# Halving the LSTM block from 16 to 8 timesteps, with the output-layer steps moved earlier and the PE filler matmuls recounted

A Trainium2 kernel in raw Bass, reviewed for correctness before it was run.

## The reference

~~~python
import numpy as np
import jax
import jax.numpy as jnp
def _softmax(x, axis=-1):
    return jax.nn.softmax(x, axis=axis)
def _gelu(x):
    return jax.nn.gelu(x, approximate=True)
def _silu(x):
    return jax.nn.silu(x)
def _sigmoid(x):
    return jax.nn.sigmoid(x)
def _layernorm(x, axis=-1, eps=1e-05):
    m = jnp.mean(x, axis=axis, keepdims=True)
    v = jnp.var(x, axis=axis, keepdims=True)
    return (x - m) / jnp.sqrt(v + eps)
def _scatter_add(tgt, idx, src, axis=0):
    return tgt.at[idx].add(src)
def _segment_sum(src, seg, n):
    return jax.ops.segment_sum(src, seg, n)
kernel_name = 'mk_cond_resid_d2_seqx_r4_0dcb30'
def setup_inputs(seed: int=0):
    np.random.seed(seed)
    _w = jnp.asarray
    def _rec_inputs():
        import jax
        import jax.numpy as jnp
        _rk = jax.random.key(seed)
        x = -0.000125 + 0.9999 * jax.random.normal(jax.random.fold_in(_rk, 1), (2, 1024, 256), jnp.float32)
        _lenS = 1024 - jax.random.randint(jax.random.fold_in(_rk, 7), (2,), 0, max(1, 1024 // 4) + 1, jnp.int32)
        _lenS2 = 1024 - jax.random.randint(jax.random.fold_in(_rk, 8), (2,), 0, max(1, 1024 // 4) + 1, jnp.int32)
        cond_1024 = -0.00493535 + 1.00056 * jax.random.normal(jax.random.fold_in(_rk, 11), (2, 256), jnp.float32)
        return (x, cond_1024)
    x, cond_1024 = _rec_inputs()
    def _L0_cond_setup():
        import jax, jax.numpy as jnp
        import numpy as np
        N, T, D, H = (64, 128, 256, 256)
        def lstm_scan(x, h0, Wx, Wh, b):
            xW = jnp.einsum('ntd,dg->ntg', x, Wx) + b
            Hdim = h0.shape[1]
            c0 = jnp.zeros_like(h0)
            def step(carry, xw_t):
                prev_h, prev_c = carry
                a = xw_t + prev_h @ Wh
                i = jax.nn.sigmoid(a[:, :Hdim])
                f = jax.nn.sigmoid(a[:, Hdim:2 * Hdim])
                o = jax.nn.sigmoid(a[:, 2 * Hdim:3 * Hdim])
                g = jnp.tanh(a[:, 3 * Hdim:])
                next_c = f * prev_c + i * g
                next_h = o * jnp.tanh(next_c)
                return ((next_h, next_c), next_h)
            _, hs = jax.lax.scan(step, (h0, c0), jnp.swapaxes(xW, 0, 1))
            return jnp.swapaxes(hs, 0, 1)
        key = jax.random.key(seed)
        k1, k2, k3, k4 = jax.random.split(key, 4)
        x = jax.random.normal(k1, (N, T, D), dtype=jnp.float32)
        h0 = jax.random.normal(k2, (N, H), dtype=jnp.float32)
        Wx = jax.random.normal(k3, (D, 4 * H), dtype=jnp.float32) / np.sqrt(D)
        Wh = jax.random.normal(k4, (H, 4 * H), dtype=jnp.float32) / np.sqrt(H)
        b = jnp.zeros((4 * H,), dtype=jnp.float32)
        return {'x': x, 'h0': h0, 'Wx': Wx, 'Wh': Wh, 'b': b}
    _L0_cond_all = _L0_cond_setup()
    _L0_cond_in = {k: v for k, v in _L0_cond_all.items() if k in ('Wx', 'Wh', 'b')}
    del _L0_cond_all
    def _L1_cond_setup():
        import jax, jax.numpy as jnp
        import numpy as np
        IN_FEATURES = 256
        OUT_FEATURES = 256
        BATCH = 32
        SEQ = 256
        EPS = 1e-08
        key = jax.random.key(seed)
        k1, k2, k3 = jax.random.split(key, 3)
        Efou = jax.random.normal(k1, (BATCH, SEQ, IN_FEATURES), dtype=jnp.float32)
        y = jax.random.normal(k2, (BATCH, IN_FEATURES), dtype=jnp.float32)
        weight = jax.random.normal(k3, (IN_FEATURES, OUT_FEATURES), dtype=jnp.float32)
        return {'Efou': Efou, 'y': y, 'weight': weight}
    _L1_cond_all = _L1_cond_setup()
    _L1_cond_in = {k: v for k, v in _L1_cond_all.items() if k in ('weight',)}
    del _L1_cond_all
    return {'x': x, 'cond_1024': cond_1024, 'L0_cond_Wx': _L0_cond_in['Wx'], 'L0_cond_Wh': _L0_cond_in['Wh'], 'L0_cond_b': _L0_cond_in['b'], 'L1_cond_weight': _L1_cond_in['weight']}
def reference(x, cond_1024, L0_cond_Wx, L0_cond_Wh, L0_cond_b, L1_cond_weight):
    import jax
    import jax.numpy as jnp
    def _L0_cond_ref(x, h0, Wx, Wh, b):
        import jax, jax.numpy as jnp
        import numpy as np
        N, T, D, H = (64, 128, 256, 256)
        def lstm_scan(x, h0, Wx, Wh, b):
            xW = jnp.einsum('ntd,dg->ntg', x, Wx) + b
            Hdim = h0.shape[1]
            c0 = jnp.zeros_like(h0)
            def step(carry, xw_t):
                prev_h, prev_c = carry
                a = xw_t + prev_h @ Wh
                i = jax.nn.sigmoid(a[:, :Hdim])
                f = jax.nn.sigmoid(a[:, Hdim:2 * Hdim])
                o = jax.nn.sigmoid(a[:, 2 * Hdim:3 * Hdim])
                g = jnp.tanh(a[:, 3 * Hdim:])
                next_c = f * prev_c + i * g
                next_h = o * jnp.tanh(next_c)
                return ((next_h, next_c), next_h)
            _, hs = jax.lax.scan(step, (h0, c0), jnp.swapaxes(xW, 0, 1))
            return jnp.swapaxes(hs, 0, 1)
        return lstm_scan(x, h0, Wx, Wh, b)
    def _L1_cond_ref(Efou, y, weight):
        import jax, jax.numpy as jnp
        import numpy as np
        IN_FEATURES = 256
        OUT_FEATURES = 256
        BATCH = 32
        SEQ = 256
        EPS = 1e-08
        scale = 1.0 / np.sqrt(np.float32(weight.shape[0]))
        ys = y * scale
        d = jax.lax.rsqrt(jnp.einsum('bi,io->bo', ys * ys, weight * weight) + EPS)
        out = jnp.einsum('bsi,io->bso', Efou * ys[:, None, :], weight) * d[:, None, :]
        return out
    x = x + _L0_cond_ref(x, cond_1024, L0_cond_Wx, L0_cond_Wh, L0_cond_b)
    x = x + _L1_cond_ref(x, cond_1024, L1_cond_weight)
    return x
_drawn_inputs = setup_inputs
def setup_inputs(seed=0):
    import zlib
    import numpy as np
    out = dict(_drawn_inputs(seed))
    spreads = {'L0_cond_b': (0.0, 0.1)}
    factors = {}
    for name, (base, spread) in spreads.items():
        noise = np.random.default_rng([zlib.crc32(name.encode()), seed]).standard_normal(out[name].shape)
        drawn = base * np.exp(spread * noise) if base else spread * noise
        out[name] = jnp.asarray(drawn.astype(out[name].dtype))
    for name, factor in factors.items():
        out[name] = (out[name] * factor).astype(out[name].dtype)
    return out
~~~

## The kernel before

This version passed the check below.

~~~python
import concourse.bass as bass
from concourse import mybir
from contextlib import ExitStack
P = 128
F32 = mybir.dt.float32
ACT = mybir.ActivationFunctionType
ALU = mybir.AluOpType
def build(nc, x, cond, Wx, Wh, b, w, out):
    B, SEQ, D = x.shape
    K = D // P
    TD = 1
    G = 4
    Q = P // G
    T = Q // B // TD
    ROWS = T * B
    SETS = 2
    NB = 4
    BODY = NB * T
    R = BODY
    NBODY = SEQ // BODY
    I_, F_, O_, G_ = range(G)
    NU, NF = 3 * B, 2 * B
    NT = NU + NF + B
    SEL = ([(3 * bb + 1, G_, bb) for bb in range(B)] + [(3 * bb + 2, I_, bb) for bb in range(B)]
           + [(NU + 2 * bb + 1, F_, bb) for bb in range(B)] + [(NU + NF + bb, O_, bb) for bb in range(B)])
    CW, C0 = 16, 3
    XSTEP = 1
    YSTEPS = list(range(4, 10))
    YDONE = YSTEPS[-1] + 1
    WARM = 2
    XS = 64
    TM = 64
    HC = 2 * K
    ctx = ExitStack()
    with ctx:
        def sb(name, shape):
            return ctx.enter_context(nc.sbuf_tensor(name, shape, F32))
        def sem(name):
            return ctx.enter_context(nc.semaphore(name))
        wx_sb = sb("wx_sb", [P, K, G * D])
        wh_sb = sb("wh_sb", [P, K, G * D])
        bias_sb = sb("bias_sb", [P, G * D])
        ready = sb("ready", [P, HC])
        ones = sb("ones", [P, Q])
        ident = sb("ident", [P, P])
        sel = sb("sel", [P, T, NT])
        xin = sb("xin", [P, D])
        xT = sb("xT", [P, K, SEQ + R, B])
        xblk = sb("xblk", [P, SETS, K, T, B])
        hst = sb("hst", [P, SETS, K, T * (Q + B)])
        xn = sb("xn", [P, K, B, R])
        gates = sb("gates", [P, K, P])
        ucst = sb("ucst", [P, NU])
        cell = sb("cell", [P, K, CW])
        tanhc = sb("tanhc", [P, K, B])
        condT = sb("condT", [P, K, B])
        ysq = sb("ysq", [P, K, B])
        yscale = sb("yscale", [P, K, B])
        w_sb = sb("w_sb", [P, K, D])
        wsq = sb("wsq", [P, K, D])
        dm = sb("dm", [P, B, D])
        wmod = sb("wmod", [P, B, K, D])
        ores = sb("ores", [P, NBODY + 1, D])
        pA = [[ctx.enter_context(nc.psum_tensor(f"pA{s}{j}", [P, 512], F32)) for j in range(K)] for s in range(SETS)]
        pT = [ctx.enter_context(nc.psum_tensor(f"pT{j}", [P, 512], F32)) for j in range(K)]
        pX = [ctx.enter_context(nc.psum_tensor(f"pX{s}", [P, 512], F32)) for s in range(2)]
        s_wx, s_wh, s_b, s_c, s_w, s_out = (sem(n) for n in ("s_wx", "s_wh", "s_b", "s_c", "s_w", "s_out"))
        s_x = sem("s_x")
        s_ms, s_id, s_xT, s_xTc, s_scale, s_setup = (sem(n) for n in ("s_ms", "s_id", "s_xT", "s_xTc", "s_scale", "s_setup"))
        s_xb, s_fill, s_hcopied = (sem(n) for n in ("s_xb", "s_fill", "s_hcopied"))
        s_a = [sem(f"s_a{j}") for j in range(K)]
        s_sa = [sem(f"s_sa{j}") for j in range(K)]
        s_t = [sem(f"s_t{j}") for j in range(K)]
        s_u = [sem(f"s_u{j}") for j in range(K)]
        s_cell = [sem(f"s_cell{j}") for j in range(K)]
        s_kept = [sem(f"s_kept{j}") for j in range(K)]
        s_th = [sem(f"s_th{j}") for j in range(K)]
        s_h = [sem(f"s_h{j}") for j in range(K)]
        s_ysq, s_dmp, s_sqrt, s_dm, s_wm, s_xn, s_y, s_yc, s_yd = (
            sem(n) for n in ("s_ysq", "s_dmp", "s_sqrt", "s_dm", "s_wm", "s_xn", "s_y", "s_yc", "s_yd"))
        block = ctx.enter_context(nc.Block())
        def chunk(q, j):
            return slice(q * D + j * P, q * D + (j + 1) * P)
        def hcols(ls, j):
            blk, t = divmod(ls, T)
            return hst[:, blk % SETS, j, (Q + B) * t:(Q + B) * t + B]
        @block.sync
        def _(sp):
            def load(body):
                for bb in range(B):
                    sp.dma_start(xin[bb * R:(bb + 1) * R, :], x[bb, bass.ds(body * R, R), :]).then_inc(s_x, 16)
            def store(body):
                for bb in range(B):
                    sp.dma_start(out[bb, bass.ds(body * R, R), :],
                                 ores[bb * R:(bb + 1) * R, bass.ds(body + 1, 1), :].rearrange("p o d -> p (o d)")).then_inc(s_out, 16)
            load(0)
            sp.dma_start(w_sb[:, :, :], w.rearrange("(k p) o -> p k o", p=P)).then_inc(s_w, 16)
            sp.dma_start(wx_sb[:, :, :], Wx.rearrange("(k p) g -> p k g", p=P)).then_inc(s_wx, 16)
            for body in (1, 2):
                sp.wait_ge(s_xT, K * body)
                load(body)
            with sp.Fori(1, NBODY - 2) as it:
                sp.wait_ge(s_xT, it * K + 2 * K)
                load(it + 2)
                sp.wait_ge(s_yc, it + 1)
                store(it - 1)
            sp.wait_ge(s_xT, NBODY * K)
            load(NBODY - 1)
            for body in range(NBODY - 3, NBODY):
                sp.wait_ge(s_yc, body + 2)
                store(body)
            sp.wait_ge(s_out, 16 * B * NBODY)
        @block.gpsimd
        def _(pool):
            pool.memset(ident[:, :], 0.0).then_inc(s_ms, 1)
            pool.wait_ge(s_ms, 1)
            pool.affine_select(out=ident[:, :], in_=ident[:, :], compare_op=ALU.not_equal, fill=1.0,
                               base=0, pattern=[[-1, P]], channel_multiplier=1).then_inc(s_id, 1)
            for n in range(HC):
                pool.memset(ready[:, n:n + 1], 0.0).then_inc(s_hcopied, 1)
            pool.wait_ge(s_xTc, K)
            pool.tensor_copy(xblk[:, 0, :, :, :], xT[:, :, 0:T, :]).then_inc(s_xb, 1)
            with pool.Fori(0, NBODY) as it:
                for n in range(NB):
                    st = n % SETS
                    blk = it * NB + n
                    pool.wait_ge(s_fill, blk + 1)
                    pool.wait_ge(s_hcopied, blk * HC + HC)
                    if n == NB - 1:
                        pool.wait_ge(s_xTc, it * K + 2 * K)
                    pool.tensor_copy(xblk[:, 1 - st, :, :, :], xT[:, :, bass.ds((it * NB + (n + 1)) * T, T), :]).then_inc(s_xb, 1)
                    for j in range(K):
                        pool.wait_ge(s_h[j], (it * NB + (n + 1)) * T + 1)
                    if n == 0:
                        pool.wait_ge(s_y, it + 1)
                    for j in range(K):
                        diag = [hst[:, m, j, :].rearrange("p (t c) -> p t c", c=Q + B)[:, :, 0:B] for m in range(SETS)]
                        xnj = xn[:, j, :, n * T:(n + 1) * T].rearrange("p b t -> p t b")
                        pool.tensor_tensor(xnj[:, 0:T - 1, :], xblk[:, st, j, 0:T - 1, :],
                                           diag[st][:, 1:T, :], ALU.add).then_inc(s_hcopied, 1)
                        pool.tensor_tensor(xnj[:, T - 1:T, :], xblk[:, st, j, T - 1:T, :],
                                           diag[1 - st][:, 0:1, :], ALU.add).then_inc(s_hcopied, 1)
        @block.scalar
        def _(act):
            for bb in range(B):
                act.dma_start(condT[:, :, bb], cond[bb, :].rearrange("(k p) -> p k", p=P),
                              allow_slow_non_contiguous=True).then_inc(s_c, 16)
            act.wait_ge(s_setup, 1)
            act.dma_start(bias_sb[0:1, :], b.rearrange("(a n) -> a n", a=1)).then_inc(s_b, 16)
            act.dma_start(wh_sb[:, :, :], Wh.rearrange("(k p) g -> p k g", p=P)).then_inc(s_wh, 16)
            act.wait_ge(s_dmp, 1)
            act.activation(dm[:, :, :], pX[0][:, :].rearrange("p (b d) -> p b d", b=B), ACT.Sqrt).then_inc(s_sqrt, 1)
            def result(slot):
                act.wait_ge(s_y, slot + 1)
                act.activation(ores[:, bass.ds(slot, 1), :].rearrange("p o d -> p (o d)"), pX[0][:, 0:D], ACT.Copy).then_inc(s_yc, 1)
            with act.Fori(0, NBODY) as it:
                i = it * BODY
                for ls in range(BODY):
                    st, t = divmod(ls, T)
                    st %= SETS
                    for j in range(K):
                        act.wait_ge(s_a[j], i + (ls + 1))
                        for lo in range(0, P, TM):
                            act.activation(gates[:, j, lo:lo + TM], pA[st][j][:, lo:lo + TM], ACT.Sigmoid).then_inc(s_sa[j], 1)
                    for j in range(K):
                        act.wait_ge(s_cell[j], i + (ls + 1))
                        act.activation(tanhc[:, j, :], pT[j][:, NT + 1:NT + NF:2], ACT.Tanh, scale=2.0).then_inc(s_th[j], 1)
                    if ls == YDONE:
                        result(it)
            result(NBODY)
        @block.tensor
        def _(pe):
            def transposes(k):
                pe.transpose(pX[1][:, k * P:(k + 1) * P], xin[:, k * P:(k + 1) * P], ident[:, :]).then_inc(s_xT, 1)
            pe.wait_ge(s_id, 1)
            pe.wait_ge(s_x, 16 * B)
            for k in range(K):
                transposes(k)
            pe.wait_ge(s_ysq, 1)
            for bb in range(B):
                for k in range(K):
                    last = pe.matmul(pX[0][:, bb * D:(bb + 1) * D], ysq[:, k, bb:bb + 1].broadcast_to([P, P]), wsq[:, k, :],
                                     start=(k == 0), stop=(k == K - 1))
            last.then_inc(s_dmp, 1)
            def fill(st, j, part):
                for q in range(G):
                    d = pA[st][j][q * Q:(q + 1) * Q, 0:P]
                    if part > 0:
                        d = pA[st][j][q * Q:q * Q + ROWS, 0:P]
                    if part == 0:
                        last = pe.matmul(d, ones[:, :], bias_sb[:, chunk(q, j)], start=True, stop=False, skip_group_check=True)
                    else:
                        last = pe.matmul(d, xblk[:, st, part - 1, :, :], wx_sb[:, part - 1, chunk(q, j)], start=False,
                                         stop=False, skip_group_check=True)
                return last
            FILLS = [(j, part) for j in range(K) for part in range(1 + K)]
            def rec(st, t, j, k, lo=0, hi=P):
                M = B * (t + 1)
                for q in range(G):
                    last = pe.matmul(pA[st][j][q * Q:q * Q + M, lo:hi], hst[:, st, k, Q * t:Q * t + M],
                                     wh_sb[:, k, q * D + j * P + lo:q * D + j * P + hi],
                                     start=False, stop=True, skip_group_check=True)
                return last
            pe.wait_ge(s_scale, 3)
            pe.wait_ge(s_xb, 1)
            for j, part in FILLS:
                last = fill(0, j, part)
            last.then_inc(s_fill, 1)
            LAYER = ([(k, wmod, lo) for k in range(K) for lo in range(0, D, P)] + [(k, ident, k * P) for k in range(K)])
            def layer(n):
                k, what, lo = LAYER[n]
                for bb in range(B):
                    rhs = ident[:, :] if what is ident else wmod[:, bb, k, lo:lo + P]
                    last = pe.matmul(pX[0][bb * R:(bb + 1) * R, lo:lo + P], xn[:, k, bb, :], rhs, start=(n == 0),
                                     stop=(n == len(LAYER) - 1), skip_group_check=True)
                if n == len(LAYER) - 1:
                    last.then_inc(s_y, 1)
            with pe.Fori(0, NBODY) as it:
                i = it * BODY
                for ls in range(BODY):
                    blk, t = divmod(ls, T)
                    st = blk % SETS
                    pe.wait_ge(s_h[0], i + (ls + 1))
                    rec(st, t, 0, 0)
                    rec(st, t, 1, 0, 0, XS)
                    pe.wait_ge(s_h[1], i + (ls + 1))
                    rec(st, t, 0, 1).then_inc(s_a[0], 1)
                    rec(st, t, 1, 0, XS, P)
                    rec(st, t, 1, 1).then_inc(s_a[1], 1)
                    for j in range(K):
                        pe.wait_ge(s_kept[j], i + (ls + 1))
                        for n in range(P // TM):
                            lo = n * TM
                            pe.wait_ge(s_sa[j], (i + ls) * (P // TM) + (n + 1))
                            last = pe.matmul(pT[j][lo:lo + TM, 0:NT], gates[:, j, lo:lo + TM], sel[:, t, :], start=True, stop=True)
                        last.then_inc(s_t[j], 1)
                    work = 0
                    n = t - (T - len(FILLS))
                    if n >= 0:
                        work = 1
                        if n == 0:
                            pe.wait_ge(s_xb, it * NB + (blk + 2))
                        last = fill(1 - st, *FILLS[n])
                        if n == len(FILLS) - 1:
                            last.then_inc(s_fill, 1)
                    if ls == XSTEP:
                        pe.wait_ge(s_x, it * (16 * B) + 2 * 16 * B)
                        for k in range(K):
                            transposes(k)
                    if ls in YSTEPS:
                        work = 1
                        if ls == YSTEPS[0]:
                            pe.wait_ge(s_hcopied, it * (NB * HC) + HC)
                        layer(YSTEPS.index(ls))
                    for _ in range(WARM - work):
                        pe.matmul(pX[0 if ls < YSTEPS[0] else 1][0:Q, 3 * P:4 * P], ones[:, :], wh_sb[:, 0, 0:P], start=True, stop=True)
            pe.wait_ge(s_hcopied, (NBODY * NB + 1) * HC)
            for n in range(len(LAYER)):
                layer(n)
        @block.vector
        def _(dve):
            dve.memset(bias_sb[:, :], 0.0).then_inc(s_setup, 1)
            dve.memset(ones[:, :], 1.0).then_inc(s_scale, 1)
            dve.memset(hst[:, :, :, :], 0.0).then_inc(s_setup, 1)
            dve.memset(sel[:, :, :], 0.0).then_inc(s_setup, 1)
            dve.memset(cell[:, :, :], 0.0).then_inc(s_setup, 1)
            dve.memset(ucst[:, :], 0.0).then_inc(s_setup, 1)
            dve.wait_ge(s_setup, 5)
            dve.memset(ucst[:, 0:NU:3], 1.0)
            dve.memset(ucst[:, 1:NU:3], -0.5).then_inc(s_setup, 1)
            dve.wait_ge(s_id, 1)
            for n, q, bb in SEL:
                dve.tensor_copy(sel[:, :, n], ident[:, q * Q + bb:(q + 1) * Q:B])
            dve.memset(xn[:, :, :, :], 0.0).then_inc(s_setup, 1)
            def untangle(k, row):
                dve.wait_ge(s_xT, row // R * K + K)
                dve.tensor_copy(xT[:, k, bass.ds(row, R), :].rearrange("p t b -> p b t"),
                                pX[1][:, k * P:(k + 1) * P].rearrange("p (b t) -> p b t", b=B)).then_inc(s_xTc, 1)
            for k in range(K):
                untangle(k, 0)
            dve.wait_ge(s_c, 16 * B)
            dve.tensor_scalar(yscale[:, :, :], condT[:, :, :], 1.0 / D ** 0.5, None, ALU.mult).then_inc(s_yd, 1)
            dve.wait_ge(s_yd, 1)
            dve.tensor_tensor(ysq[:, :, :], yscale[:, :, :], yscale[:, :, :], ALU.mult).then_inc(s_yd, 1)
            dve.wait_ge(s_yd, 2)
            dve.wait_ge(s_w, 16)
            dve.tensor_tensor(wsq[:, :, :], w_sb[:, :, :], w_sb[:, :, :], ALU.mult).then_inc(s_ysq, 1)
            dve.wait_ge(s_wx, 16)
            dve.wait_ge(s_wh, 16)
            dve.wait_ge(s_b, 16)
            gsl = slice(G_ * D, (G_ + 1) * D)
            dve.tensor_scalar(bias_sb[:, gsl], bias_sb[:, gsl], 2.0, None, ALU.mult)
            dve.tensor_scalar(wx_sb[:, :, gsl], wx_sb[:, :, gsl], 2.0, None, ALU.mult).then_inc(s_scale, 1)
            dve.tensor_scalar(wh_sb[:, :, gsl], wh_sb[:, :, gsl], 2.0, None, ALU.mult).then_inc(s_scale, 1)
            dve.wait_ge(s_sqrt, 1)
            dve.reciprocal(dm[:, :, :], dm[:, :, :]).then_inc(s_dm, 1)
            dve.wait_ge(s_dm, 1)
            for bb in range(B):
                for k in range(K):
                    dve.scalar_tensor_tensor(out=wmod[:, bb, k, :], in0=w_sb[:, k, :], scalar=yscale[:, k, bb:bb + 1],
                                             in1=dm[:, bb, :], op0=ALU.mult, op1=ALU.mult).then_inc(s_wm, 1)
            dve.wait_ge(s_wm, B * K)
            for j in range(K):
                dve.memset(tanhc[:, j, :], 0.0).then_inc(s_kept[j], 1)
                dve.tensor_copy(hcols(0, j), condT[:, j, :]).then_inc(s_h[j], 1)
            with dve.Fori(0, NBODY) as it:
                i = it * BODY
                for ls in range(BODY):
                    blk, t = divmod(ls, T)
                    if t == T - 1:
                        dve.wait_ge(s_hcopied, it * (NB * HC) + (blk + 1) * HC)
                    for step, j in (("u", 0), ("cell", 0), ("u", 1), ("h", 0), ("cell", 1), ("keep", 0), ("h", 1), ("keep", 1)):
                        if step == "u":
                            dve.wait_ge(s_t[j], i + (ls + 1))
                            dve.tensor_tensor_scan(cell[:, j, C0:C0 + 11:2], pT[j][:, 0:NU], ucst[:, :], 0.0,
                                                   ALU.mult, ALU.add).then_inc(s_u[j], 1)
                        elif step == "cell":
                            dve.wait_ge(s_u[j], i + (ls + 1))
                            dve.tensor_tensor_scan(pT[j][:, NT:NT + NF], pT[j][:, NU:NU + NF],
                                                   cell[:, j, C0 + 1:C0 + 11:3], 0.0, ALU.mult, ALU.add).then_inc(s_cell[j], 1)
                        elif step == "keep":
                            dve.wait_ge(s_cell[j], i + (ls + 1))
                            dve.tensor_copy(cell[:, j, C0 + 1:C0 + 8:6], pT[j][:, NT + 1:NT + NF:2]).then_inc(s_kept[j], 1)
                        else:
                            dve.wait_ge(s_th[j], i + (ls + 1))
                            dve.tensor_tensor(hcols(ls + 1, j), tanhc[:, j, :], pT[j][:, NU + NF:NT], ALU.mult).then_inc(s_h[j], 1)
                    if ls == XSTEP + 1:
                        for k in range(K):
                            untangle(k, (it + 1) * R)
_INS = ['x', 'cond_1024', 'L0_cond_Wx', 'L0_cond_Wh', 'L0_cond_b', 'L1_cond_weight']
_OUTS = [((2, 1024, 256), 'float32')]
def kernel(**inputs):
    import numpy as _np
    import concourse.bacc as _bacc
    from concourse import mybir as _mybir
    from concourse.bass_utils import run_bass_kernel_spmd as _run
    nc = _bacc.Bacc("TRN2", target_bir_lowering=False, num_devices=1)
    arrays, args = {}, []
    for name in _INS:
        a = _np.ascontiguousarray(inputs[name])
        arrays[f"in_{name}_dram"] = a
        args.append(nc.dram_tensor(f"in_{name}_dram", a.shape, _mybir.dt.from_np(a.dtype), kind="ExternalInput").ap())
    for i, (shape, dtype) in enumerate(_OUTS):
        dt = _mybir.dt.from_np(_np.dtype(dtype))
        args.append(nc.dram_tensor(f"out_{i}_dram", shape, dt, kind="ExternalOutput").ap())
    build(nc, *args)
    r = _run(nc, [arrays], core_ids=[0])
    got = tuple(r.results[0][f"out_{i}_dram"] for i in range(len(_OUTS)))
    return got[0]
~~~

## The change

The kernel runs a two-batch LSTM scan and a modulated linear layer, with 64 timesteps unrolled per loop body. This version gives each PSUM gate block 8 timesteps instead of 16, so each input-projection and recurrent matmul fills at most 16 of the 32 rows in a quadrant. A body now holds eight blocks. The six pieces of the output layer move to steps 2 to 7, where they coincide with the six fill pieces, and both are counted as work so that no filler matmul is issued there.

~~~diff
--- before.py
+++ after.py
@@ -7,15 +7,15 @@
 ALU = mybir.AluOpType
 def build(nc, x, cond, Wx, Wh, b, w, out):
     B, SEQ, D = x.shape
     K = D // P
-    TD = 1
+    TD = 2
     G = 4
     Q = P // G
     T = Q // B // TD
     ROWS = T * B
     SETS = 2
-    NB = 4
+    NB = 8
     BODY = NB * T
     R = BODY
     NBODY = SEQ // BODY
     I_, F_, O_, G_ = range(G)
@@ -24,9 +24,9 @@
     SEL = ([(3 * bb + 1, G_, bb) for bb in range(B)] + [(3 * bb + 2, I_, bb) for bb in range(B)]
            + [(NU + 2 * bb + 1, F_, bb) for bb in range(B)] + [(NU + NF + bb, O_, bb) for bb in range(B)])
     CW, C0 = 16, 3
     XSTEP = 1
-    YSTEPS = list(range(4, 10))
+    YSTEPS = list(range(2, 8))
     YDONE = YSTEPS[-1] + 1
     WARM = 2
     XS = 64
     TM = 64
@@ -247,9 +247,9 @@
                         pe.wait_ge(s_x, it * (16 * B) + 2 * 16 * B)
                         for k in range(K):
                             transposes(k)
                     if ls in YSTEPS:
-                        work = 1
+                        work += 1
                         if ls == YSTEPS[0]:
                             pe.wait_ge(s_hcopied, it * (NB * HC) + HC)
                         layer(YSTEPS.index(ls))
                     for _ in range(WARM - work):
@@ -269,9 +269,9 @@
             dve.memset(ucst[:, 0:NU:3], 1.0)
             dve.memset(ucst[:, 1:NU:3], -0.5).then_inc(s_setup, 1)
             dve.wait_ge(s_id, 1)
             for n, q, bb in SEL:
-                dve.tensor_copy(sel[:, :, n], ident[:, q * Q + bb:(q + 1) * Q:B])
+                dve.tensor_copy(sel[:, :, n], ident[:, q * Q + bb:q * Q + ROWS:B])
             dve.memset(xn[:, :, :, :], 0.0).then_inc(s_setup, 1)
             def untangle(k, row):
                 dve.wait_ge(s_xT, row // R * K + K)
                 dve.tensor_copy(xT[:, k, bass.ds(row, R), :].rearrange("p t b -> p b t"),
~~~

## The check

The check is the build for the chip, then a run in the instruction-level simulator with its race detector on. The run must end, and the outputs must be finite and agree with the reference within bounds. The ways it can end:

A. it passes
B. a data race: two accesses to the same memory (SBUF, PSUM or DRAM) that nothing orders, a PSUM bank conflict among them
C. a semaphore race: a wait that different increments can meet, or an increment or clear that is not ordered with a wait and can change what the wait sees
D. deadlock or hang: instructions wait on each other for ever, whether the build finds the cycle, the simulator stops, or the run times out
E. NaN or inf turns up in an output or on the way
F. wrong values: finite, but they differ from the reference by more than the check allows
G. a read of memory that was never written or still holds another tile's data, or an access out of bounds
H. the build refuses the kernel: no space, an operand or instruction that the hardware rules do not allow, or a check of the builder such as low-precision accumulation
I. the chip stops the program with an error

## The review, before the run

Constants after the change: T=8, ROWS=16, NB=8. BODY=R=64 and NBODY=16 are unchanged, so the x loads, transposes, `untangle` and stores keep their counts.

**Filler matmuls and the pX banks (least trusted).** Fillers go to `pX[0 if ls < YSTEPS[0] else 1]`, and `YSTEPS[0]` is now 2. DVE untangles pX[1] at ls=2, so a filler at ls=2 or 3 could collide with that read.
- Fills run at `n = t - (T - len(FILLS))` = t-2, that is t=2..7. At ls=2..7 the fill sets `work = 1` and the layer adds one, so `range(WARM - work)` is empty.
- The first pX[1] filler is at ls=8. By then PE has waited for `s_h` from step 7, which DVE issues after untangling.
- At ls=0 and 1 fillers go to pX[0]. ACT last read it at ls=8 of the previous body, and PE has since waited for later `s_sa` counts.
- ACT reads pX[0] at `YDONE`=8, when fillers use pX[1]. The layer accumulates over ls=2..7 with no filler clearing its written-bits.

**pA rows 16 to 31 of each quadrant.** ACT applies Sigmoid to all 128 partitions. Part 0 of `fill` writes all 32 rows with `start=True`, so the unused rows hold the bias and are finite. Later parts write `q * Q:q * Q + ROWS`, which matches the 16 columns of xblk. The sel rows for unused partitions are zero.

**sel.** `ident[:, q * Q + bb:q * Q + ROWS:B]` gives 8 elements for bb=0 and for bb=1, equal to T.

**hst windows.** Each half has 8·34=272 columns. Step t reads 32t to 34t+2, at most 240. Earlier h pairs end at 34t-32, before the window for t<16, so the leading columns stay zero. The `diag` reshape is exact.

**pA reuse.** The fill of set 1-st starts at t=2. PE already waited for `s_sa` of the previous block's last step. All six pieces finish at t=7, before the next block's first `rec`.

**xblk.**
- The Pool copy in block blk makes `s_xb` equal blk+2, exactly what PE waits for with `it * NB + (blk + 2)`.
- The overwritten set was consumed by PE (`s_fill` ≥ blk+1) and by Pool's own adds (`s_hcopied` ≥ blk·4+4).
- NB=8 is even, so set parity is the same in every body.

**hst reuse.** At t=7 DVE waits for `(blk + 1) * HC` plus the body base. With four initial increments this means the adds through block blk-1 are done, which frees the set about to be written.

**xn.** PE's layer at ls=2 waits for `it*32+4`, all adds of the previous body. Pool's n=0 add waits for `s_y` ≥ it+1, which PE raises at ls=7.

**Deadlock search.**
- PE at ls=2 needs the Pool copy for n=0, which precedes Pool's `s_y` wait, so PE reaches ls=7.
- Pool then adds block 0. PE at ls=10 and DVE at ls=15 need only that and later Pool work.
- DVE at ls=7 needs only the previous body's last add.
- Pool at n=7 needs the untangle done at ls=2.

No cycle appears.

**Final counts.** `s_hcopied` ends at 4+128·4=516, which equals `(NBODY * NB + 1) * HC`. `s_h` ends at 1025, as Pool's last wait requires. `s_y` and `s_yc` reach 17.

**Bounds.** The last xT slice is 1024..1031 of 1088 rows, and those rows were written by the last untangle.

**Build limits.** There are still eight PSUM banks. hst, sel and xblk shrink. Output partitions still start at 0, 32, 64 and 96, as the Trainium skill's TensorE page requires for column tiles, and M up to 16 was already exercised by `rec`.

**Numerics.** Each gate still receives bias, two input products and two recurrent products in the same order, so values should not move.

Chances: A 92%, B 3%, C 1%, D 1%, E 0.5%, F 1.5%, G 0.5%, H 0.5%, I 0%.

Forecast: A.

## The result

The version passed the check.

## An earlier try

An earlier version of this change deadlocked:

~~~text
DeadlockException: Deadlock detected!
simulate(): machine quiescent with 43 timeline(s) still parked — deadlock:
  core 0 I-1700: parked on DeviceAcquire { device: Engine { engine: PE, component: WAIT_STAGE }, role: OTHER, parts: DeviceParts { mask: 65535, mode: 0 } }
  core 0 I-1700: parked on SemWait { wait: SyncWait { sync_type: semaphore, id: 113, ant_name: Some("s_xb"), wait_mode: sem_ge_reg, wait_value: None, wait_reg: Some("PE_tmp_1697") }, receive_overhead_ns: 29 }
  core 0 I-1701: parked on DeviceAcquire { device: Engine { engine: PE, component: WAIT_STAGE }, role: OTHER, parts: DeviceParts { mask: 65535, mode: 0 } }
  core 0 I-1702: parked on DeviceAcquire { device: Engine { engine: PE, component: WAIT_STAGE }, role: OTHER, parts: DeviceParts { mask: 65535, mode: 0 } }
  core 0 I-1703: parked on DeviceAcquire { device: Engine { engine: PE, component: WAIT_STAGE }, role: OTHER, parts: DeviceParts { mask: 65535, mode: 0 } }
  core 0 I-1704: parked on DeviceAcquire { device: Engine { engine: PE, component: WAIT_STAGE }, role: OTHER, parts: DeviceParts { mask: 65535, mode: 0 } }
[cut]
~~~

From that version to this one:

~~~diff
--- before.py
+++ after.py
@@ -25,7 +25,7 @@
            + [(NU + 2 * bb + 1, F_, bb) for bb in range(B)] + [(NU + NF + bb, O_, bb) for bb in range(B)])
     CW, C0 = 16, 3
     XSTEP = 1
-    YSTEPS = [8, 9, 16, 17, 24, 25]
+    YSTEPS = list(range(2, 8))
     YDONE = YSTEPS[-1] + 1
     WARM = 2
     XS = 64
@@ -248,7 +248,7 @@
                         for k in range(K):
                             transposes(k)
                     if ls in YSTEPS:
-                        work = 1
+                        work += 1
                         if ls == YSTEPS[0]:
                             pe.wait_ge(s_hcopied, it * (NB * HC) + HC)
                         layer(YSTEPS.index(ls))
~~~

## Which parts matter

Each of these was run through the same check:

- the change without its part at lines 11 to 11 (from `TD = 1`) of the kernel before: was refused by the build ("IndexError: slice (Some(128), Some(256), None) for dimension 0 is out of range [0, 128] for [128, 256] /   line 346, in kernel: build(nc, *args) /   line 87, in build: @block.sync")
- the change without its part at lines 17 to 17 (from `NB = 4`) of the kernel before: was refused by the build ("AssertionError: tensor_copy free size mismatch: AP[0] has 64 elements per partition, AP[1] has 128 elements per partition /   line 346, in kernel: build(nc, *args) /   line 260, in build: @block.vector")
- the change without its part at lines 28 to 28 (from `YSTEPS = list(range(4, 10))`) of the kernel before: passed the check

## Why

The kernel passed, and the runs above bear on two of its risky places: where the layer steps end, and that `TD` and `NB` move together. The others rest on counts from the code.

**Where the layer ends, and the Pool's order.**
- The Pool's program comes first. At n=0 it copies the next x block and raises `s_xb`. It then stops at `pool.wait_ge(s_y, it + 1)` before block 0's adds overwrite `xn`. Only after those adds does n=1 copy again.
- In PE's program, the wait `pe.wait_ge(s_xb, it * NB + (blk + 2))` falls at t=2, so block 1's wait is at ls=10. The `s_y` increment sits in the last layer step.
- Counted in the first trip, `s_xb` is 1 before the loop, 2 after n=0 and 3 after n=1. PE at ls=10 asks for 3.
- In the earlier try the last of `YSTEPS = [8, 9, 16, 17, 24, 25]` is 25, which PE reaches after ls=10. The Pool at n=0 waits for an `s_y` that PE would raise at ls=25. PE at ls=10 waits for the Pool's n=1 copy. Neither can move.
- The printed deadlock shows a wait on `s_xb` with the register `PE_tmp_1697`, which fits. The Pool's own line is not in the part printed, and the trip comes from the count.
- In this version `list(range(2, 8))` raises `s_y` at ls=7. The run that kept `list(range(4, 10))` raises it at ls=9, still before ls=10, and it passed.

By count, the last layer step must be at most 9. With T=16 the same wait fell at ls=26, so steps ending at 25 would have fitted there. Halving T moved the limit. That combination was not run.

The earlier try differs also in `work = 1`. Its layer steps have t=0 or 1 and the fills have t=2 to 7, so both spellings of `work` give the same count there. The placement of the steps is therefore the cause.

**pX[1] against DVE's untangle.** Fillers move to `pX[1]` from ls=2, and `untangle` reads that bank at the end of DVE's ls=2. At ls=2 to 7 the fill gives 1 and `work += 1` makes 2, so `range(WARM - work)` is empty. From ls=4, PE's `s_h` wait already lies behind the untangle. With `work = 1` kept, one filler at ls=2 and one at ls=3 would touch that bank with nothing ordering them against DVE. Not run.

**Rows 16 to 31 of each quadrant.** ACT applies Sigmoid to all 128 partitions of `pA`. Part 0 of `fill` still writes all 32 rows with `start=True`, so these rows hold the bias. The zero rows of `sel` then drop them. Had part 0 also been cut to `ROWS`, those rows would never be written. ACT's Sigmoid would then read memory that was never written; a chip would read whatever was left there. Not run.

**Sizes that must move together.**
- With `TD = 1` and `NB = 8`, BODY is 128 and two batches need 256 rows of `xin`. The build refused the slice.
- With `TD = 2` and `NB = 4`, R is 32 and the untangle offers 64 elements against 128. The build refused that too.
- The slice `q * Q + bb:q * Q + ROWS:B` gives T=8 elements. The old slice gives 16, a similar mismatch. Not run.

**Set parity.** `st = n % SETS` restarts in each body, which holds because 8 is even.

**Not settled.** No run isolates `work += 1` or the `sel` slice. No timing is shown, so whether shorter blocks are faster is open.

## On a chip

The Trainium skill's page "ScalarE: Activation LUTs" gives table error budgets for sigmoid and tanh. The change leaves those calls as they were, and nothing shown compares a chip run with the reference or gives a time.

## The review in hindsight

The forecast of A was right. The step that decided it is in the deadlock search: "PE at ls=2 needs the Pool copy for n=0, which precedes Pool's `s_y` wait, so PE reaches ls=7", followed by the note that PE at ls=10 and DVE at ls=15 need only what the Pool does after that. This is the cycle on which the earlier try stopped.

The filler count, `work` equal to 2 on ls=2 to 7, was also worked out with numbers. It closed the pX[1] question.

What the review lacks is a margin. It called the fillers and pX banks the least trusted place and treated the Pool order as a chain that happens to hold. It did not turn the chain into a limit, although the lines give it: block 1's `s_xb` wait is at ls=10, so the last layer step may be at most 9. That number would have shown that the margin is two steps, and that halving T had cut the limit from 25 to 9.

## What to carry to other kernels

When a block length in a software pipeline is shortened, recompute the step at which each engine next needs a helper engine, and check that everything the helper waits for is raised before that step. Work that, by count, lies within the old limit can fall behind the new wait and close a cycle, as in the earlier try. When filler work shares PSUM banks with real work, recount the filler per step after every move. Check also that the constants which multiply to one size are changed together.
